# A change to a kernel

A Trainium2 kernel in raw Bass. Each change is traced through the code before it is run; then its result is given, and at the end why.

## The inputs

The reference program's inputs, by name, type and shape:

~~~text
L0_attn_x: float32 [2, 2048, 128]
L0_attn_Wq: float32 [128, 128]
L0_attn_Wk: float32 [128, 128]
L0_attn_Wv: float32 [128, 128]
L0_attn_Wo: float32 [128, 128]
L0_attn_Wf: float32 [16, 128]
L0_attn_delta: float32 [16]
L0_attn_norm_weight: float32 [128]
L0_ffn_Wr: float32 [8, 128]
L0_ffn_W1: float32 [8, 512, 128]
L0_ffn_W2: float32 [8, 128, 512]
L0_ffn_W3: float32 [8, 512, 128]
~~~

## The kernel

This version passes the check below. Parts that the changes do not touch are left out, as marked.

~~~python
from contextlib import ExitStack
import numpy as np
import concourse.bass as bass
from concourse import mybir
F32 = mybir.dt.float32
F16 = mybir.dt.float16
BF16 = mybir.dt.bfloat16
I32 = mybir.dt.int32
ALU = mybir.AluOpType
ACT = mybir.ActivationFunctionType
AX_X = mybir.AxisListType.X
P = 128
BATCH, SEQ, D = 2, 2048, 128
TOK = BATCH * SEQ
NCH = TOK // P
CPB = NCH // BATCH
H, HD = 16, 8
SUB = 64
NS = P // SUB
E, FF = 8, 512
FB = FF // P
R = E - 1
GRP = 4
NGRP = NCH // GRP
NBLK = NCH + R - 1
ROW = D + 1
LN_EPS, RMS_EPS = 1e-5, 1e-6
WS = 64.0
QS = 2.0 * WS
OS = QS * QS * WS
BIG = -1.0e30
DROWS = 3 * H + 3 * NS + SUB
NLB, NSEL = 3 * H, 3 * NS
COLS = {}
_at = 0
for _name, _n in [("ident", P), ("hmask", H), ("smask", NS),
                  ("rank", P), ("ones", P), ("cum", P), ("suffix", P), ("expand", P),
                  ("scan0", R * NCH), ("one7", R), ("order", R), ("fill", NCH), ("blk", NBLK)]:
    COLS[_name] = (_at, _at + _n)
    _at += _n
NCONST = _at
NKEPT = COLS["smask"][1]
def constants():
    k = np.arange(P)[:, None]
    m = np.arange(P)[None, :]
    same = (k // SUB) == (m // SUB)
    c = np.zeros((P, NCONST), np.float32)
    def put(name, v):
        a, b = COLS[name]
        c[:, a:b] = v
# ... lines 51 to 61 left out
    put("hmask", k % H == np.arange(H)[None])
    put("smask", k // SUB == np.arange(NS)[None])
    return c
def decay_constants():
    j = np.arange(P)
    left = np.zeros((NSEL + SUB, P), np.float32)
    for p in range(3):
        for s in range(NS):
            left[p * NS + s] = (j // SUB == s)
    left[NSEL:] = (np.arange(SUB)[:, None] == (j % SUB)[None])
    right = np.zeros((DROWS, H, SUB), np.float32)
    for p in range(3):
        for h in range(H):
            right[p * H + h, h] = -1
    right[NLB + NSEL:] = np.where(np.arange(SUB)[None, None, :] < np.arange(SUB)[:, None, None], BIG, 0)
    def bits(a):
        return (np.ascontiguousarray(a).view(np.uint32) >> 16).astype(np.uint16)
    return bits(left), bits(right.reshape(DROWS, H * SUB))
def build(nc, x, wqkv, wo, wrf, delta, nw, w13, w2, const, dleft, dright, out,
          qk_scr, lb_scr, xsort, ytok):
    dleft, dright = dleft.bitcast(BF16), dright.bitcast(BF16)
    with ExitStack() as ctx:
        def sb(name, shape, dt=F32):
            return ctx.enter_context(nc.sbuf_tensor(name, shape, dt))
        def sem(name):
            return ctx.enter_context(nc.semaphore(name))
        def wait(eng, s, value):
            if isinstance(value, int) and value <= 0:
                return
            eng.wait_ge(s, value)
        def at(eng, value):
            return value if isinstance(value, int) else eng.snap(value)
        def loop(eng, count, body, peel=1, start=0):
            for i in range(start, start + peel):
                body(i)
            if start + peel < count:
                with eng.Fori(start + peel, count) as i:
                    body(i)
        class Region:
            def __init__(self, name, kib):
                self.tensor, self.at, self.size = sb(name, [P, kib * 256]), 0, kib * 256
            def take(self, shape, dt=F32):
                per = 1 if dt in (F32, I32) else 2
                n = int(np.prod(shape[1:]))
                words = -(-n // per)
                a = self.at
                self.at += words
                assert self.at <= self.size, (self.at, self.size)
                v = self.tensor[0:shape[0], a:a + words]
                if dt != F32:
                    v = v.bitcast(dt)
                names = "abcd"[:len(shape) - 1]
                if len(shape) > 2:
                    v = v.rearrange(f"p ({' '.join(names)}) -> p {' '.join(names)}",
                                    **{k: m for k, m in zip(names[1:], shape[2:])})
                return v
            def again(self, at=0):
                self.at = at
        PS = ctx.enter_context(nc.psum_tensor("PS", [P, 8, 512], F32))
        kept_cst = sb("kept_cst", [P, NKEPT])
# ... lines 122 to 129 left out
        sdec = sb("sdec", [P, NCH, H])
        dec = sb("dec", [P, NCH * NS])
        small = sb("small", [P, 12, NCH])
        mean_var = sb("mean_var", [P, 2, GRP, 2])
# ... lines 134 to 147 left out
        Z = Region("Z", 48)
# ... lines 149 to 154 left out
        eq = Z.take([P, NCH, R])
        oh = Z.take([P, NCH, R])
        tt = Z.take([P, R, NCH])
        incl = Z.take([P, R, NCH])
        off = Z.take([P, R, NCH])
        bcmp = Z.take([1, NBLK, R - 1])
        bsum = Z.take([1, NBLK])
        nblk = Z.take([P, 3, R])
        zf = Z.take([P, NCH, H])
        zm = Z.take([P, NCH, H])
        ze = Z.take([P, NCH, H])
        wstage = Z.take([P, 4, 2, FF])
        Z.again()
        qT = Z.take([P, TOK])
        k2 = Z.take([P, NCH, D])
        v_sb = Z.take([P, NCH, D])
        Z.again()
        w2_sb = Z.take([P, E, FB, D])
        def cc(name):
            a, b = COLS[name]
            return kept_cst[:, a:b] if b <= NKEPT else early_cst[:, a - NKEPT:b - NKEPT]
        C = Region("C", 44)
        xnT = C.take([P, 2, GRP * P])
        zero = C.take([P, NBLK, ROW])
        C.again()
        kT = C.take([P, 4, GRP * P])
        parts = C.take([P, 4, GRP, 4, P], F16)
        parts_end = C.at
        lbT = C.take([P, 8 * P])
        lbS = C.take([P, 3, 8 * P], BF16)
        lb_end = C.at
        C.again()
        ebuf = C.take([P, 2, H * SUB // 2])
        state = C.take([P, 2, NS, D])
        kd = C.take([P, 2, D])
        o1 = C.take([P, 2 * D])[:, 0:D]
        pbuf = C.take([P, 2, H * SUB])
        qk_odd = C.take([3 * HD, 2, H * P], F16)
        assert C.at == parts_end
        hid0 = C.take([P, 2, FF])
        v2 = C.take([P, 2, H * NS * HD])
        um = C.take([P, 2, NS, D])
        q_now = C.take([P, 2, P])
        o_sb = C.take([P, 2, D])
        squares = C.take([P, 2, D])
        oT = C.take([P, 2, D])
        late = C.at
        assert late >= lb_end
        qk_even = C.take([3 * HD, 2, H * P], F16)
        qk_st = (qk_even, qk_odd)
        C.again()
        silu = C.take([P, 2, FF])
        hid = C.take([P, 2, FF])
        ysb = C.take([P, 2, D])
        yt = C.take([P, NCH, D])
        C.again(late)
        xrow = C.take([P, 2, ROW])
        xsh = C.take([P, 2, P], F16)
        xsl = C.take([P, 2, P], F16)
        dL = sb("dL", [DROWS, NCH, P], BF16)
        dR = sb("dR", [DROWS, 2, H * SUB], BF16)
        class Sems(dict):
            def __missing__(self, name):
                self[name] = sem(name)
                return self[name]
        S = Sems()
        NCONSTDMA = 4
        lg = PS[:, 2:4, :].rearrange("p b (c n) -> p (b c) n", n=2 * 512 // NCH)
        rank_ps = PS[:, 4, 0:NCH * R].rearrange("p (c e) -> p c e", e=R)
        ntok_ps = PS[:, 4, NCH * R:2 * NCH * R].rearrange("p (c e) -> p e c", e=R)
        def chunk(i, b, k=0):
            return ((b - k) % 2) * CPB + i + (b - k) // 2
        LEAD = 4
        NQ = 4
        def quarter(q):
            return slice(q * NCH // NQ, (q + 1) * NCH // NQ)
        block = ctx.enter_context(nc.Block())
        @block.sync
        def _(sp):
            def load_x(i):
                for u in range(4):
                    gs = bass.ds(at(sp, (4 * i + u) * GRP), GRP)
                    wait(sp, S[f"x_in{u}"], 16 * i)
                    sp.dma_start(x_sb[:, gs, :], x.rearrange("(c p) d -> p c d", p=P)[:, gs, :]
                                 ).then_inc(S[f"x_in{u}"], 16)
            loop(sp, NGRP // 4, load_x)
            def load_w(i):
                for u in range(4):
                    e = at(sp, 4 * i + u)
                    wait(sp, S["w_lo"], 4 * i + u - 3)
                    sp.dma_start(wstage[:, u, :, :], w13[:, bass.ds(e, 1)].rearrange("p o w f -> p (o w) f")
                                 ).then_inc(S[f"stage_in{u}"], 16)
            load_w(0)
            for dst, src in ((w2_first[:], w2[:, 0]), (nw_sb[:], nw), (wo_raw, wo), (wraw, wqkv)):
                sp.dma_start(dst, src).then_inc(S["weights_in"], 16)
            for b in range(2):
                sp.dma_start(dR[0:NLB, b, :], dright[0:NLB, :]).then_inc(S["dstat_in"], 16)
                sp.dma_start(dR[NLB + NSEL:DROWS, b, :], dright[NLB + NSEL:DROWS, :]).then_inc(S["dstat_in"], 16)
            sp.dma_start(dL[NLB:DROWS, :, :], dleft.unsqueeze(1).broadcast_to([NSEL + SUB, NCH, P])
                         ).then_inc(S["dstat_in"], 16)
            load_w(1)
            sp.wait_ge(S["lb_parts"], 3)
            for k in range(4):
                for p in range(3):
                    sp.dma_start(lb_scr[p, 8 * k:8 * k + 8].rearrange("c s h i -> h (c s) i"),
                                 lbS[32 * k:32 * k + H, p, :].rearrange("p (n i) -> p n i", i=SUB)
                                 ).then_inc(S["lb_moved"], 16)
            sp.wait_ge(S["lb_moved"], 16 * 12)
            for p in range(3):
                sp.dma_start(dL[p * H:(p + 1) * H].rearrange("p c (s i) -> p (c s) i", i=SUB),
                             lb_scr[p].rearrange("c s h i -> h (c s) i")).then_inc(S["dl_in"], 16)
            def store_parts(g):
                v = g % 4
                sp.wait_ge(S["qk_hi"], 2 * g + 2)
                sp.wait_ge(S["qk_lo"], 2 * g + 2)
                if g == 4:
                    sp.wait_ge(S["qk_out0"], 16)
                    load_stack(0, 0)
                    for b in range(2):
                        load_exponents(chunk(0, b), b)
                sp.dma_start(qk_scr[g * GRP:(g + 1) * GRP].rearrange("c k r i -> r (c k) i"),
                             parts[:, v].rearrange("p c k i -> p (c k) i")).then_inc(S[f"qk_out{v}"], 16)
            def load_stack(cs, b):
                of_chunk = qk_scr[bass.ds(cs, 1)].rearrange("o k r i -> (o k) r i")
                sp.dma_start(qk_st[b][0:2 * HD], of_chunk.rearrange("(t k) (d h) i -> (k d) t (h i)", k=2, h=H)
                             ).then_inc(S[f"st_in{b}"], 16)
                sp.dma_start(qk_st[b][2 * HD:3 * HD], of_chunk[0::3].rearrange("t (d h) i -> d t (h i)", h=H)
                             ).then_inc(S[f"st_in{b}"], 16)
            def load_exponents(cs, b):
                sp.dma_start(dR[NLB:NLB + NSEL, b, :],
                             lb_scr[:, bass.ds(cs, 1)].rearrange("p o s h i -> (p o) s (h i)")
                             ).then_inc(S[f"dr_in{b}"], 16)
            for g in range(NGRP):
                store_parts(g)
            def load_step(i):
                for b in range(2):
                    n, c = 2 * i + b, chunk(i, b)
                    tok, cs = bass.ds(at(sp, c * P), P), at(sp, c)
                    used, products_used = at(sp, n - 1), at(sp, 2 * n - 2)
                    wait(sp, S["pe_a"], products_used)
                    wait(sp, S["pe_d"], products_used)
                    if isinstance(n, int) and n == 1:
                        for v in range(4):
                            sp.wait_ge(S[f"qk_out{v}"], 16 * (NGRP // 4))
                    if not (isinstance(n, int) and n == 0):
                        load_stack(cs, b)
                    if not (isinstance(n, int) and n < 2):
                        load_exponents(cs, b)
                    if isinstance(n, int) and n == 0:
                        sp.wait_ge(S["lb_moved"], 16 * 12)
                        sp.wait_ge(S["qk_f32"], 2 * NGRP)
                    wait(sp, S["pe_i"], used)
                    sp.dma_start(q_now[:, b, :], qT[:, tok]).then_inc(S[f"q_in{b}"], 16)
            loop(sp, CPB, load_step)
            for b in range(2):
                sp.wait_ge(S[f"scattered{b}"], 16 * CPB)
            sp.wait_ge(S["pe_a"], 2 * NCH - 2)
            def load_rows(i):
                for u in range(2):
                    n = 2 * i + u
                    tok = bass.ds(at(sp, n * P), P)
                    wait(sp, S["xs_ps"], n - 1)
                    wait(sp, S["id_copied"], n - 1)
                    sp.dma_start(xrow[:, u, :], xsort[tok, :]).then_inc(S[f"xrow_in{u}"], 16)
            load_rows(0)
            for b in range(2):
                sp.wait_ge(S[f"q_in{b}"], 16 * CPB)
            sp.dma_start(w2_sb[:, 1:E], w2[:, 1:E]).then_inc(S["w2_in"], 16)
            loop(sp, NBLK // 2, load_rows, peel=0, start=1)
            for u in range(2):
                sp.wait_ge(S[f"y_out{u}"], 16 * (NBLK // 2))
            token_rows = [t[0:TOK].rearrange("(c p) d -> p c d", p=P) for t in (ytok, out)]
            for q in range(NQ):
                sp.dma_start(yt[:, quarter(q)], token_rows[0][:, quarter(q)]).then_inc(S[f"yt_in{q}"], 16)
            for q in range(NQ):
                sp.wait_ge(S["dve_out"], (q + 1) * NCH // NQ)
                sp.dma_start(token_rows[1][:, quarter(q)], yt[:, quarter(q)]).then_inc(S["stored"], 16)
            sp.wait_ge(S["stored"], 16 * NQ)
        @block.gpsimd
        def _(pool):
# ... lines 335 to 341 left out
            def low(i):
                for u in range(2):
                    g = 2 * i + u
                    cols = bass.ds(g * GRP * P, GRP * P)
                    pool.wait_ge(S["xnT_sb"], g + 1)
                    pool.wait_ge(S["xh_ready"], g + 1)
                    pool.tensor_tensor(xl[:, cols], xnT[:, u, :], xh[:, cols], ALU.subtract).then_inc(S["xl_ready"], 1)
            loop(pool, NGRP // 2, low)
            pool.dma_start(xsort.rearrange("(p n) r -> p n r", n=NBLK), zero).then_inc(S["init_out"], 16)
            pool.wait_ge(S["lbT_sb"], 1)
            pool.wait_ge(S["tot_ps"], 1)
            for p in range(2):
                pool.wait_ge(S["lb_parts"], p + 1)
                pool.tensor_tensor(lbT, lbT, lbS[:, p, :], ALU.subtract).then_inc(S["lb_rest"], 1)
            def low_parts():
                def group(i):
                    for v in range(4):
                        g = 4 * i + v
                        cols = bass.ds(g * GRP * P, GRP * P)
                        wait(pool, S[f"qk_out{v}"], 16 * i)
                        for t, src in ((0, qT[:, cols]), (1, kT[:, v, :])):
                            pool.wait_ge(S["qk_hi"], 2 * g + 1 + t)
                            pool.tensor_tensor(parts[:, v, :, 1 + t, :], src.rearrange("p (c i) -> p c i", i=P),
                                               parts[:, v, :, 3 * t, :], ALU.subtract).then_inc(S["qk_lo"], 1)
                loop(pool, NGRP // 4, group)
            pool.wait_ge(S["const_in"], 16 * NCONSTDMA)
            pool.wait_ge(S["init_out"], 16)
            pool.wait_ge(S["slots"], 1)
            def scatter(n):
                b, c = n % 2, chunk(n // 2, n % 2)
                wait(pool, S[f"scattered{b}"], 16 * (n // 2))
                pool.indirect_dma_start(xsort, bass.IndirectOffsetOnAxis(ap=slot_i[:, c:c + 1], axis=0),
                                        rows[:, c, :], None).then_inc(S[f"scattered{b}"], 16)
            for n in range(NCH):
                b, c = n % 2, chunk(n // 2, n % 2)
                if n == 0:
                    low_parts()
                    pool.wait_ge(S["decays"], 3)
                    pool.wait_ge(S["k2_ready"], NGRP)
                    pool.wait_ge(S["v_ready"], NGRP)
                    pool.wait_ge(S["lb_moved"], 16 * 12)
                    pool.wait_ge(S["qk_hi"], 2 * NGRP)
                    pool.wait_ge(S["qk_lo"], 2 * NGRP)
                wait(pool, S["pe_u"], n - 1)
                pool.tensor_tensor(kd[:, b, :].rearrange("p (d h) -> p d h", h=H),
                                   k2[:, c, :].rearrange("p (d h) -> p d h", h=H),
                                   sdec[:, c, :].unsqueeze(1).broadcast_to([P, HD, H]),
                                   ALU.mult).then_inc(S["pool_kd"], 1)
                wait(pool, S["pe_av"], n - 1)
                pool.tensor_tensor(v2[:, b, :].rearrange("p (h s e) -> p h s e", s=NS, e=HD),
                                   v_sb[:, c, :].rearrange("p (h e) -> p h e", e=HD).unsqueeze(2)
                                   .broadcast_to([P, H, NS, HD]),
                                   cc("smask").unsqueeze(1).unsqueeze(3).broadcast_to([P, H, NS, HD]),
                                   ALU.mult).then_inc(S["pool_v2"], 1)
                for k in range(n and n + LEAD, min(n + LEAD + 1, NCH)):
                    scatter(k)
            for n in range(NBLK):
# ... lines 399 to 411 left out
        def _(act):
# ... lines 413 to 416 left out
            def deviation(g):
                gs = slice(g * GRP, (g + 1) * GRP)
                act.wait_ge(S["ln_aggr"], g + 1)
                act.activation(sdv[:, gs], mean_var[:, g % 2, :, 1], ACT.Sqrt, bias=eps_ln).then_inc(S["ln_sd"], 1)
            deviation(0)
            for g in range(NGRP):
                u = g % 2
                if g + 1 < NGRP:
                    deviation(g + 1)
                act.wait_ge(S["xnT_ps"], g + 1)
                wait(act, S["logits_ready"], g - 1)
                wait(act, S["xl_ready"], g - 1)
                act.activation(xnT[:, u, :], PS[:, u, :], ACT.Copy).then_inc(S["xnT_sb"], 1)
                act.activation(xh[:, g * GRP * P:(g + 1) * GRP * P], PS[:, u, :], ACT.Copy).then_inc(S["xh_ready"], 1)
                act.wait_ge(S[f"stage_in{g % 4}"], 16 * (g // 4) + 16)
                act.activation(w13h[:, g, :, 0, :], wstage[:, g % 4, :, :], ACT.Copy, scale=WS).then_inc(S["w_hi"], 1)
            act.wait_ge(S["weights_in"], 16 * 4)
            act.activation(wqh[:], wraw.rearrange("p w d -> p (w d)"), ACT.Copy, scale=WS).then_inc(S["wq_hi"], 1)
            act.wait_ge(S["forget_abs"], 1)
            act.activation(ze, ze, ACT.Exp).then_inc(S["forget_exp"], 1)
            act.wait_ge(S["router_in"], 1)
            act.activation(rexp, rl, ACT.Exp).then_inc(S["router_exp"], 1)
            act.wait_ge(S["forget_exp"], 1)
            act.activation(ze, ze, ACT.Ln, bias=one).then_inc(S["forget_ln"], 1)
            act.wait_ge(S["lbT_ps"], 1)
            act.activation(lbT, PS[:, 0:2, :].rearrange("p b n -> p (b n)"), ACT.Copy).then_inc(S["lbT_sb"], 1)
            act.wait_ge(S["lbT_sb"], 1)
            act.activation(lbS[:, 0, :], lbT, ACT.Copy).then_inc(S["lb_parts"], 1)
            act.wait_ge(S["cum_ps"], 1)
            act.activation(elb[:].rearrange("p c h -> p (c h)"), PS[:, 5, :], ACT.Exp).then_inc(S["decays"], 1)
            act.activation(sdec[:].rearrange("p c h -> p (c h)"), PS[:, 6, :], ACT.Exp).then_inc(S["decays"], 1)
            for p in range(1, 3):
                act.wait_ge(S["lb_rest"], p)
                act.activation(lbS[:, p, :], lbT, ACT.Copy).then_inc(S["lb_parts"], 1)
            act.wait_ge(S["tot_ps"], 1)
            act.activation(dec[:].rearrange("p (k n) -> p k n", k=4), PS[:, 0:4, 0:NCH * NS // 4], ACT.Exp
                           ).then_inc(S["decays"], 1)
            def project(i):
                for v in range(4):
                    g, u = 4 * i + v, v % 2
                    act.wait_ge(S["q_ps"], g + 1)
                    act.activation(qT[:, bass.ds(g * GRP * P, GRP * P)], PS[:, 4 * u, :], ACT.Tanh, scale=0.5 / WS)
                    wait(act, S["qk_hi"], 2 * g - 6)
                    wait(act, S["qk_lo"], 2 * g - 6)
                    act.activation(kT[:, v, :], PS[:, 4 * u + 1, :], ACT.Tanh, scale=0.5 / WS).then_inc(S["qk_tanh"], 1)
                    act.wait_ge(S["kv_ps"], g + 1)
                    kv = PS[:, 4 * u + 2:4 * u + 4, :].rearrange("p b (c n) -> p b c n", n=2 * D)
                    of_group = bass.ds(g * GRP, GRP)
                    act.activation(k2[:, of_group, :].rearrange("p (b c) d -> p b c d", c=2), kv[:, :, :, 0:D], ACT.Tanh,
                                   scale=0.5 / WS).then_inc(S["k_tanh"], 1)
                    act.activation(v_sb[:, of_group, :].rearrange("p (b c) d -> p b c d", c=2),
                                   kv[:, :, :, D:2 * D], ACT.Copy).then_inc(S["v_ready"], 1)
            act.wait_ge(S["xl_ready"], NGRP)
            act.wait_ge(S["init_out"], 16)
            act.wait_ge(S["w_lo"], E)
            act.wait_ge(S["wo_ready"], 1)
            act.wait_ge(S["slots"], 1)
            act.wait_ge(S["blocks_known"], 1)
            loop(act, NGRP // 4, project)
            def attend(i):
                for b in range(2):
                    n = 2 * i + b
                    known = isinstance(n, int)
                    def has(k):
                        return not known or 0 <= n - k < NCH
                    def decays(half):
                        act.wait_ge(S["pe_d"], 2 * n + half + 1)
                        wait(act, S["dve_p"], 2 * n + half - 1)
                        act.activation(ebuf[:, half, :], PS[:, 0, :], ACT.Exp).then_inc(S["act_e"], 1)
                    if has(0):
                        decays(0)
                    if has(3):
                        u = (b - 3) % 2
                        act.wait_ge(S["pe_w"], n - 2)
                        act.wait_ge(S[f"scattered{u}"], 16 * (i + (b - 3) // 2) + 16)
                        act.activation(attn[:, bass.ds(chunk(i, b, 3), 1), :].rearrange("p o d -> p (o d)"),
                                       PS[:, 6 + u, 256:384], ACT.Copy).then_inc(S["act_attn"], 1)
                    if has(0):
                        decays(1)
                        act.wait_ge(S["g_a"], n + 1)
                        wait(act, S["g_y"], n - 1)
                        act.activation(hid0[:, b, :], PS[:, 2, :], ACT.Tanh, scale=0.5 / WS).then_inc(S["g_tanh"], 1)
                    if has(2):
                        wait(act, S["act_ss"], n - 3)
                        act.wait_ge(S["dve_o"], n - 1)
                        act.activation(squares[:, b, :], o_sb[:, b, :], ACT.Square,
                                       accum_out=ssq[:, bass.ds(chunk(i, b, 2), 1)]).then_inc(S["act_ss"], 1)
                        act.wait_ge(S["pe_t"], n - 1)
                        wait(act, S["pe_w"], n - 3)
                        act.activation(oT[:, b, :], PS[:, 4 + b, 384:512], ACT.Copy).then_inc(S["act_ot"], 1)
            act.wait_ge(S["lb_moved"], 16 * 12)
            act.wait_ge(S["qk_lo"], 2 * NGRP)
            act.wait_ge(S["k2_ready"], NGRP)
            def sorted_hi(n, u):
                act.wait_ge(S["xs_ps"], n + 1)
                wait(act, S["f_b"], n - 1)
                wait(act, S["xs_lo"], n - 1)
                act.activation(xsh[:, u, :], PS[:, u, 0:P], ACT.Copy).then_inc(S["xs_hi"], 1)
            loop(act, CPB, attend, peel=2)
            sorted_hi(0, 0)
            sorted_hi(1, 1)
            attend(CPB)
            act.wait_ge(S["pe_w"], NCH)
            act.wait_ge(S["scattered1"], 16 * CPB)
            act.activation(attn[:, NCH - 1, :], PS[:, 7, 256:384], ACT.Copy).then_inc(S["act_attn"], 1)
            def silu_of(n, u):
                act.wait_ge(S["f_a"], n + 1)
                wait(act, S["f_h"], n - 1)
                act.activation(silu[:, u, :], PS[:, 2 + 4 * u, :], ACT.Silu, scale=1.0 / WS).then_inc(S["f_silu"], 1)
            def y_copy(n, u, turn):
                act.wait_ge(S["f_y"], n + 1)
                wait(act, S[f"y_out{u}"], 16 * turn)
                act.activation(ysb[:, u, :], PS[:, 4 + u, 0:D], ACT.Copy).then_inc(S["y_sb"], 1)
            def routed(i):
                for v in range(2):
                    n, u = 2 * i + 1 + v, (1 + v) % 2
                    sorted_hi(n + 1, 1 - u)
                    silu_of(n, u)
                    y_copy(n - 1, 1 - u, i)
# ... lines 536 to 539 left out
            act.activation(sdv, ssq, ACT.Sqrt, scale=1.0 / D, bias=eps_rms).then_inc(S["rms_sd"], 1)
            loop(act, NBLK // 2 - 1, routed, start=1)
            silu_of(NBLK - 1, 1)
            y_copy(NBLK - 2, 0, NBLK // 2 - 1)
            y_copy(NBLK - 1, 1, NBLK // 2 - 1)
        @block.vector
        def _(dve):
            count = {}
            def link(ins, name):
                count[name] = count.get(name, 0) + 1
                ins.then_inc(S[name], 1)
                dve.wait_ge(S[name], count[name])
# ... lines 552 to 554 left out
            dve.memset(lf[:, NCH * H:], 0.0)
            assert NGRP == E
            def statistics(g):
                u = g % 2
# ... lines 559 to 569 left out
            def low_w(e):
                dve.wait_ge(S["w_hi"], e + 1)
                dve.scalar_tensor_tensor(w13h[:, e, :, 1, :], wstage[:, e % 4, :, :], WS, w13h[:, e, :, 0, :],
                                         ALU.mult, ALU.subtract).then_inc(S["w_lo"], 1)
# ... lines 574 to 611 left out
            link(dve.tensor_tensor(eq, eq, cc("order").unsqueeze(1).broadcast_to([P, NCH, R]), ALU.mult), "router")
# ... lines 613 to 644 left out
            def gate(i):
                for v in range(4):
# ... lines 647 to 652 left out
                    dve.wait_ge(S["qk_f32"], 2 * g + 2)
                    wait(dve, S[f"qk_out{v}"], 16 * i)
                    for t, src in ((0, qT[:, cols]), (1, kT[:, v, :])):
                        dve.tensor_copy(parts[:, v, :, 3 * t, :], src.rearrange("p (c i) -> p c i", i=P)
# ... lines 657 to 661 left out
                    dve.scalar_tensor_tensor(keys, keys, 1.0, kv[:, :, :, 0:D], ALU.add, ALU.mult
                                             ).then_inc(S["k2_ready"], 1)
            loop(dve, NGRP // 4, gate)
            dve.wait_ge(S["lb_moved"], 16 * 12)
            dve.wait_ge(S["decays"], 3)
            dve.wait_ge(S["gates"], 2)
            dve.wait_ge(S["qk_lo"], 2 * NGRP)
            link(dve.memset(state[:, :, 0, :], 0.0), "state_zero")
            def finish(i, b):
                n = 2 * i + b
                u, c = (b - 1) % 2, chunk(i, b, 1)
                dve.wait_ge(S["pe_i"], n)
                dve.wait_ge(S["dve_s1"], n)
                dve.scalar_tensor_tensor(state[:, u, 0, :], state[:, u, 1, :], dec[:, bass.ds(c * NS + 1, 1)],
                                         um[:, u, 1, :], ALU.mult, ALU.add).then_inc(S["dve_s0"], 1)
                dve.wait_ge(S["pe_av"], n)
                wait(dve, S["dve_o"], n - 1)
                dve.tensor_tensor(o1.rearrange("p (h d) -> p h d", d=HD),
                                  PS[:, 4 + u, 256:384].rearrange("p (h d) -> p h d", d=HD),
                                  elb[:, bass.ds(c, 1), :].rearrange("p o h -> p (o h)").unsqueeze(2).broadcast_to([P, H, HD]),
                                  ALU.mult).then_inc(S["dve_o1"], 1)
                dve.wait_ge(S["dve_o1"], n)
                wait(dve, S["pe_t"], n - 2)
                wait(dve, S["act_ss"], n - 2)
                av = PS[0:SUB, 4 + u, 0:2 * D].rearrange("p (h s e) -> p h s e", s=NS, e=HD)
                for s in range(NS):
                    tok = slice(s * SUB, (s + 1) * SUB)
                    last = dve.tensor_tensor(o_sb[tok, u, :].rearrange("p (h e) -> p h e", e=HD),
                                             o1[tok, :].rearrange("p (h e) -> p h e", e=HD),
                                             av[:, :, s, :], ALU.add)
                last.then_inc(S["dve_o"], 1)
                dve.wait_ge(S["g_y"], n)
                cx = bass.ds(n - 1, 1)
                x_rows = x_sb[:, cx, :].rearrange("p o d -> p (o d)")
                dve.scalar_tensor_tensor(x_rows, PS[:, 6 + u, 384:512], g0[:, cx], x_rows,
                                         ALU.mult, ALU.add).then_inc(S["dve_y"], 1)
            def attend(i):
                for b in range(2):
                    n, c = 2 * i + b, chunk(i, b)
                    for half in range(2):
                        dve.wait_ge(S["act_e"], 2 * n + half + 1)
                        dve.wait_ge(S["pe_a"], 2 * n + half + 1)
                        wait(dve, S["pe_av"], n - 1)
                        if isinstance(n, int) and n == 0:
                            for v in range(2):
                                dve.wait_ge(S[f"qk_out{v}"], 16 * (NGRP // 4))
                        dve.tensor_tensor(pbuf[:, b, half * 512:(half + 1) * 512], ebuf[:, half, :], PS[:, 1, :],
                                          ALU.mult).then_inc(S["dve_p"], 1)
                    dve.wait_ge(S["g_tanh"], n + 1)
                    dve.scalar_tensor_tensor(hid0[:, b, :], hid0[:, b, :], 1.0, PS[:, 2, :], ALU.add, ALU.mult
                                             ).then_inc(S["g_silu"], 1)
                    dve.wait_ge(S["g_silu"], n + 1)
                    dve.wait_ge(S["g_b"], n + 1)
                    dve.tensor_tensor(hid0[:, b, :], hid0[:, b, :], PS[:, 3, :], ALU.mult).then_inc(S["g_h"], 1)
                    dve.wait_ge(S["pe_u"], n + 1)
                    wait(dve, S["dve_s0"], n - 1)
                    dve.tensor_tensor(um[:, b].rearrange("p s (h e) -> p s h e", e=HD),
                                      PS[:, 6 + b, 0:2 * D].rearrange("p (h s e) -> p s h e", s=NS, e=HD),
                                      cc("hmask").unsqueeze(1).unsqueeze(3).broadcast_to([P, NS, H, HD]),
                                      ALU.mult).then_inc(S["dve_um"], 1)
                    dve.wait_ge(S["dve_um"], n + 1)
                    wait(dve, S["pe_i"], n - 1)
                    dve.scalar_tensor_tensor(state[:, b, 1, :], state[:, b, 0, :], dec[:, bass.ds(c * NS, 1)],
                                             um[:, b, 0, :], ALU.mult, ALU.add).then_inc(S["dve_s1"], 1)
                    if not (isinstance(n, int) and n == 0):
                        finish(i, b)
            def sorted_lo(n, u, turn):
                dve.wait_ge(S[f"xrow_in{u}"], 16 * turn + 16)
                dve.tensor_copy(ids[:, bass.ds(n, 1)], xrow[:, u, D:ROW].bitcast(I32)).then_inc(S["id_copied"], 1)
                dve.wait_ge(S["xs_hi"], n + 1)
                wait(dve, S["f_b"], n - 1)
                dve.tensor_tensor(xsl[:, u, :], PS[:, u, 0:P], xsh[:, u, :], ALU.subtract).then_inc(S["xs_lo"], 1)
            loop(dve, CPB, attend, peel=2)
            sorted_lo(0, 0, 0)
            sorted_lo(1, 1, 0)
            finish(CPB, 0)
            def hidden(n, u):
                dve.wait_ge(S["f_silu"], n + 1)
                dve.wait_ge(S["f_b"], n + 1)
                wait(dve, S["f_y"], n - 1)
                dve.tensor_tensor(hid[:, u, :], silu[:, u, :], PS[:, 3 + 4 * u, :], ALU.mult).then_inc(S["f_h"], 1)
            def routed(i):
                for v in range(2):
                    n, u = 2 * i + 1 + v, (1 + v) % 2
                    sorted_lo(n + 1, 1 - u, i + 1)
                    hidden(n, u)
# ... lines 748 to 750 left out
            dve.reciprocal(rstd, sdv).then_inc(S["rms"], 1)
            loop(dve, NBLK // 2 - 1, routed, peel=0, start=1)
            hidden(NBLK - 1, 1)
            dve.wait_ge(S["x_done"], NCH)
# ... lines 755 to 760 left out
        def _(pe):
            def mm(out_, lhsT, rhs, start=True, stop=True):
                return pe.matmul(out_, lhsT, rhs, start=start, stop=stop)
            def split_product(out_, a_hi, a_lo, b_hi, b_lo):
                mm(out_, a_hi, b_hi, True, False)
                mm(out_, a_hi, b_lo, False, False)
                return mm(out_, a_lo, b_hi, False, True)
# ... lines 768 to 795 left out
            for k in range(4):
                rows_k = slice(32 * k, 32 * k + H)
                last = mm(PS[:, k, 0:NCH * NS // 4], cc("expand")[rows_k],
                          lbT[rows_k, :].rearrange("p (n i) -> p n i", i=SUB)[:, :, SUB - 1])
            last.then_inc(S["tot_ps"], 1)
            pe.wait_ge(S["decays"], 3)
            pe.wait_ge(S["wq_lo"], 1)
            pe.wait_ge(S["xl_ready"], NGRP)
            def project(i):
                for u in range(2):
                    g = 2 * i + u
                    cols = bass.ds(g * GRP * P, GRP * P)
                    if isinstance(g, int) and g == 1:
                        pe.wait_ge(S["slots"], 1)
                    wait(pe, S["qk_f32"], 2 * g - 2)
                    for t in range(2):
                        w = slice(t * D, (t + 1) * D)
                        last = split_product(PS[:, 4 * u + t, :], wqh[:, w], wql[:, w], xh[:, cols], xl[:, cols])
                    last.then_inc(S["q_ps"], 1)
                    wait(pe, S["k2_ready"], g - 1)
                    wait(pe, S["v_ready"], g - 1)
                    for j in range(GRP):
                        tok = bass.ds(g * GRP * P + j * P, P)
                        last = split_product(PS[:, 4 * u + 2 + j // 2, (j % 2) * 2 * D:(j % 2 + 1) * 2 * D],
                                             xh[:, tok], xl[:, tok], wqh[:, D:3 * D], wql[:, D:3 * D])
                    last.then_inc(S["kv_ps"], 1)
            loop(pe, NGRP // 2, project)
            def up(e, w, bank, hi, lo):
                for f in range(FB):
                    cols = slice(f * P, (f + 1) * P)
                    wt = [w13h[:, bass.ds(e, 1), w, part, cols].rearrange("p o f -> p (o f)") for part in range(2)]
                    last = split_product(PS[:, bank, cols], wt[0], wt[1], hi, lo)
                return last
            def down(weights, hidden, out_):
                for f in range(FB):
                    last = mm(out_, hidden[:, f * P:(f + 1) * P], weights[:, f, :], f == 0, f == FB - 1)
                return last
# ... lines 833 to 836 left out
            pe.wait_ge(S["dstat_in"], 16 * 5)
            pe.wait_ge(S["dl_in"], 16 * 3)
            pe.wait_ge(S["weights_in"], 16 * 4)
            pe.wait_ge(S["wo_ready"], 1)
            pe.wait_ge(S["state_zero"], 1)
            def step(i, b):
                n = 2 * i + b
                known = isinstance(n, int)
                def has(k):
                    return not known or 0 <= n - k < NCH
                u = 1 - b
                if has(0):
                    def weights(half):
                        pe.wait_ge(S[f"dr_in{b}"], 16 * i + 16)
                        wait(pe, S["act_e"], 2 * n + half)
                        mm(PS[:, 0, :], dL[:, bass.ds(chunk(i, b), 1), :].rearrange("p o t -> p (o t)"),
                           dR[:, b, half * 512:(half + 1) * 512]).then_inc(S["pe_d"], 1)
                        pe.wait_ge(S[f"st_in{b}"], 32 * i + 32)
                        wait(pe, S["dve_p"], 2 * n + half)
                        for h in range(half * H // 2, (half + 1) * H // 2):
                            for s in range(NS):
                                sub = slice(s * SUB, (s + 1) * SUB)
                                tok = slice(h * P + s * SUB, h * P + (s + 1) * SUB)
                                last = mm(PS[sub, 1, (h % 8) * SUB:(h % 8 + 1) * SUB],
                                          qk_st[b][:, 1, tok], qk_st[b][:, 0, tok])
                        last.then_inc(S["pe_a"], 1)
# ... lines 863 to 873 left out
                if has(0):
# ... lines 875 to 878 left out
                    wait(pe, S["dve_y"], n - 1)
                    mm(PS[:, 6 + b, 0:2 * D], kd[:, b, :], v2[:, b, :]).then_inc(S["pe_u"], 1)
                if has(1):
                    pe.wait_ge(S["dve_s1"], n)
# ... lines 883 to 885 left out
                    pe.wait_ge(S[f"q_in{u}"], 16 * (i + (b - 1) // 2) + 16)
                    for s in range(NS):
                        tok = slice(s * SUB, (s + 1) * SUB)
                        last = mm(PS[tok, 4 + u, 256:384], q_now[:, u, tok], state[:, u, s, :])
                    last.then_inc(S["pe_i"], 1)
                    pe.wait_ge(S["dve_p"], 2 * n)
                    for h in range(H):
                        last = mm(PS[0:SUB, 4 + u, h * NS * HD:(h + 1) * NS * HD],
                                  pbuf[:, u, h * SUB:(h + 1) * SUB], v2[:, u, h * NS * HD:(h + 1) * NS * HD])
                    last.then_inc(S["pe_av"], 1)
                    pe.wait_ge(S["g_h"], n)
# ... lines 897 to 903 left out
            def attend(i):
                for b in range(2):
                    step(i, b)
            def turn_rows(n, u, turn):
                pe.wait_ge(S[f"xrow_in{u}"], 16 * turn + 16)
                wait(pe, S["xs_lo"], n - 1)
                pe.transpose(PS[:, u, 0:P], xrow[:, u, 0:D], cc("ident")).then_inc(S["xs_ps"], 1)
            block_expert = [pe.alloc_register(f"block_expert{k}") for k in range(5)]
            def experts_of(n, count):
                pe.load(block_expert[:count], expert[0:1, bass.ds(n, count)])
                return [pe.snap(reg, min_val=1, max_val=E - 1) for reg in block_expert[:count]]
            def up_routed(n, u, e):
                pe.wait_ge(S["xs_hi"], n + 1)
                pe.wait_ge(S["xs_lo"], n + 1)
                wait(pe, S["f_silu"], n - 1)
                wait(pe, S["f_h"], n - 1)
                for w in range(2):
                    up(e, w, 2 + 4 * u + w, xsh[:, u, :], xsl[:, u, :]).then_inc(S["f_" + "ab"[w]], 1)
            def down_routed(n, u, e):
                pe.wait_ge(S["f_h"], n + 1)
                wait(pe, S["y_sb"], n - 1)
                down(w2_sb[:, bass.ds(e, 1)].rearrange("p o f d -> p (o f) d"), hid[:, u, :], PS[:, 4 + u, 0:D]
                     ).then_inc(S["f_y"], 1)
            loop(pe, CPB, attend, peel=2)
            pe.wait_ge(S["act_e"], 2 * NCH)
            pe.wait_ge(S["dve_p"], 2 * NCH)
            turn_rows(0, 0, 0)
            turn_rows(1, 1, 0)
            step(CPB, 0)
            pe.wait_ge(S["g_h"], NCH)
            up_routed(0, 0, experts_of(0, 1)[0])
            step(CPB, 1)
            pe.wait_ge(S["act_attn"], NCH)
            pe.wait_ge(S["dve_y"], NCH)
            pe.wait_ge(S["w2_in"], 16)
            def routed(i):
                e = experts_of(4 * i, 5)
                for v in range(4):
                    n, u = 4 * i + 1 + v, (1 + v) % 2
                    turn_rows(n + 1, 1 - u, 2 * i + (v + 2) // 2)
                    up_routed(n, u, e[v + 1])
                    down_routed(n - 1, 1 - u, e[v])
            assert (NBLK - 2) % 4 == 0
            loop(pe, (NBLK - 2) // 4, routed)
            e = experts_of(NBLK - 2, 2)
            up_routed(NBLK - 1, 1, e[1])
            down_routed(NBLK - 2, 0, e[0])
            down_routed(NBLK - 1, 1, e[1])
def kernel(L0_attn_x, L0_attn_Wq, L0_attn_Wk, L0_attn_Wv, L0_attn_Wo, L0_attn_Wf, L0_attn_delta,
# ... lines 953 to 956 left out
    arrays = {
        "x": np.ascontiguousarray(L0_attn_x).reshape(TOK, D),
        "wqkv": np.ascontiguousarray(np.stack(
            [np.asarray(w).reshape(H, HD, D).transpose(1, 0, 2).reshape(D, D).T for w in (L0_attn_Wq, L0_attn_Wk)]
            + [np.asarray(L0_attn_Wv).T], 1)),
        "wo": np.ascontiguousarray(np.asarray(L0_attn_Wo).T),
# ... lines 963 to 972 left out
    args = [nc.dram_tensor(n, a.shape, mybir.dt.from_np(a.dtype), kind="ExternalInput").ap() for n, a in arrays.items()]
    args.append(nc.dram_tensor("out", (TOK, D), F32, kind="ExternalOutput").ap())
    for n, shape, dt in (("qk_scr", (NCH, 4, D, P), F16), ("lb_scr", (3, NCH, NS, H, SUB), BF16),
                         ("xsort", (NBLK * P, ROW), F32), ("ytok", (TOK + NBLK * P, D), F32)):
        args.append(nc.dram_tensor(n, shape, dt, kind="Internal").ap())
# ... lines 978 to 981 left out
~~~

## The check

Each version is built for the chip and then run in the instruction-level simulator with its race detector on. The run must end, and the outputs must be finite and agree with the reference within bounds. A version can fail by a data race, a semaphore race, a deadlock, NaN or inf, wrong values, a read of memory that it has not written, or a refusal by the build. The simulator fills memory that was never written with NaN and refuses most reads of bytes that still belong to an earlier tile.

## Change 1, to the kernel above

~~~diff
--- before.py
+++ after.py
@@ -178,6 +178,7 @@
         zero = C.take([P, NBLK, ROW])
         C.again()
         kT = C.take([P, 4, GRP * P])
+        kT_end = C.at
         parts = C.take([P, 4, GRP, 4, P], F16)
         parts_end = C.at
         lbT = C.take([P, 8 * P])
@@ -187,16 +188,19 @@
         ebuf = C.take([P, 2, H * SUB // 2])
         state = C.take([P, 2, NS, D])
         kd = C.take([P, 2, D])
-        o1 = C.take([P, 2 * D])[:, 0:D]
-        pbuf = C.take([P, 2, H * SUB])
+        o1 = C.take([P, D])
+        assert C.at <= kT_end
+        C.again(kT_end)
         qk_odd = C.take([3 * HD, 2, H * P], F16)
-        assert C.at == parts_end
+        assert C.at == kT_end + (parts_end - kT_end) // 2
         hid0 = C.take([P, 2, FF])
-        v2 = C.take([P, 2, H * NS * HD])
         um = C.take([P, 2, NS, D])
-        q_now = C.take([P, 2, P])
         o_sb = C.take([P, 2, D])
         squares = C.take([P, 2, D])
+        assert C.at == parts_end
+        pbuf = C.take([P, 2, H * SUB])
+        v2 = C.take([P, 2, H * NS * HD])
+        q_now = C.take([P, 2, P])
         oT = C.take([P, 2, D])
         late = C.at
         assert late >= lb_end
@@ -253,16 +257,6 @@
             sp.dma_start(dL[NLB:DROWS, :, :], dleft.unsqueeze(1).broadcast_to([NSEL + SUB, NCH, P])
                          ).then_inc(S["dstat_in"], 16)
             load_w(1)
-            sp.wait_ge(S["lb_parts"], 3)
-            for k in range(4):
-                for p in range(3):
-                    sp.dma_start(lb_scr[p, 8 * k:8 * k + 8].rearrange("c s h i -> h (c s) i"),
-                                 lbS[32 * k:32 * k + H, p, :].rearrange("p (n i) -> p n i", i=SUB)
-                                 ).then_inc(S["lb_moved"], 16)
-            sp.wait_ge(S["lb_moved"], 16 * 12)
-            for p in range(3):
-                sp.dma_start(dL[p * H:(p + 1) * H].rearrange("p c (s i) -> p (c s) i", i=SUB),
-                             lb_scr[p].rearrange("c s h i -> h (c s) i")).then_inc(S["dl_in"], 16)
             def store_parts(g):
                 v = g % 4
                 sp.wait_ge(S["qk_hi"], 2 * g + 2)
@@ -272,6 +266,10 @@
                     load_stack(0, 0)
                     for b in range(2):
                         load_exponents(chunk(0, b), b)
+                if g == NGRP - 1:
+                    for v in range(2):
+                        sp.wait_ge(S[f"qk_out{v}"], 16 * (NGRP // 4))
+                    load_stack(chunk(0, 1), 1)
                 sp.dma_start(qk_scr[g * GRP:(g + 1) * GRP].rearrange("c k r i -> r (c k) i"),
                              parts[:, v].rearrange("p c k i -> p (c k) i")).then_inc(S[f"qk_out{v}"], 16)
             def load_stack(cs, b):
@@ -284,8 +282,24 @@
                 sp.dma_start(dR[NLB:NLB + NSEL, b, :],
                              lb_scr[:, bass.ds(cs, 1)].rearrange("p o s h i -> (p o) s (h i)")
                              ).then_inc(S[f"dr_in{b}"], 16)
+            def store_exponents():
+                sp.wait_ge(S["lb_parts"], 3)
+                for k in range(4):
+                    for p in range(3):
+                        sp.dma_start(lb_scr[p, 8 * k:8 * k + 8].rearrange("c s h i -> h (c s) i"),
+                                     lbS[32 * k:32 * k + H, p, :].rearrange("p (n i) -> p n i", i=SUB)
+                                     ).then_inc(S["lb_moved"], 16)
+            def load_exponent_rows():
+                sp.wait_ge(S["lb_moved"], 16 * 12)
+                for p in range(3):
+                    sp.dma_start(dL[p * H:(p + 1) * H].rearrange("p c (s i) -> p (c s) i", i=SUB),
+                                 lb_scr[p].rearrange("c s h i -> h (c s) i")).then_inc(S["dl_in"], 16)
             for g in range(NGRP):
                 store_parts(g)
+                if g == 0:
+                    store_exponents()
+                if g == 1:
+                    load_exponent_rows()
             def load_step(i):
                 for b in range(2):
                     n, c = 2 * i + b, chunk(i, b)
@@ -293,19 +307,18 @@
                     used, products_used = at(sp, n - 1), at(sp, 2 * n - 2)
                     wait(sp, S["pe_a"], products_used)
                     wait(sp, S["pe_d"], products_used)
-                    if isinstance(n, int) and n == 1:
-                        for v in range(4):
+                    if isinstance(n, int) and n == 2:
+                        for v in range(2, 4):
                             sp.wait_ge(S[f"qk_out{v}"], 16 * (NGRP // 4))
-                    if not (isinstance(n, int) and n == 0):
+                    if not (isinstance(n, int) and n < 2):
                         load_stack(cs, b)
-                    if not (isinstance(n, int) and n < 2):
                         load_exponents(cs, b)
                     if isinstance(n, int) and n == 0:
                         sp.wait_ge(S["lb_moved"], 16 * 12)
                         sp.wait_ge(S["qk_f32"], 2 * NGRP)
                     wait(sp, S["pe_i"], used)
                     sp.dma_start(q_now[:, b, :], qT[:, tok]).then_inc(S[f"q_in{b}"], 16)
-            loop(sp, CPB, load_step)
+            loop(sp, CPB, load_step, peel=2)
             for b in range(2):
                 sp.wait_ge(S[f"scattered{b}"], 16 * CPB)
             sp.wait_ge(S["pe_a"], 2 * NCH - 2)
@@ -445,15 +458,18 @@
             act.wait_ge(S["cum_ps"], 1)
             act.activation(elb[:].rearrange("p c h -> p (c h)"), PS[:, 5, :], ACT.Exp).then_inc(S["decays"], 1)
             act.activation(sdec[:].rearrange("p c h -> p (c h)"), PS[:, 6, :], ACT.Exp).then_inc(S["decays"], 1)
-            for p in range(1, 3):
-                act.wait_ge(S["lb_rest"], p)
-                act.activation(lbS[:, p, :], lbT, ACT.Copy).then_inc(S["lb_parts"], 1)
             act.wait_ge(S["tot_ps"], 1)
             act.activation(dec[:].rearrange("p (k n) -> p k n", k=4), PS[:, 0:4, 0:NCH * NS // 4], ACT.Exp
                            ).then_inc(S["decays"], 1)
+            def exponent_part(p):
+                act.wait_ge(S["lb_rest"], p)
+                act.activation(lbS[:, p, :], lbT, ACT.Copy).then_inc(S["lb_parts"], 1)
+            exponent_part(1)
             def project(i):
                 for v in range(4):
                     g, u = 4 * i + v, v % 2
+                    if isinstance(i, int) and g == 1:
+                        exponent_part(2)
                     act.wait_ge(S["q_ps"], g + 1)
                     act.activation(qT[:, bass.ds(g * GRP * P, GRP * P)], PS[:, 4 * u, :], ACT.Tanh, scale=0.5 / WS)
                     wait(act, S["qk_hi"], 2 * g - 6)
@@ -495,6 +511,9 @@
                         decays(1)
                         act.wait_ge(S["g_a"], n + 1)
                         wait(act, S["g_y"], n - 1)
+                        if isinstance(n, int) and n == 0:
+                            for v in range(2, 4):
+                                act.wait_ge(S[f"qk_out{v}"], 16 * (NGRP // 4))
                         act.activation(hid0[:, b, :], PS[:, 2, :], ACT.Tanh, scale=0.5 / WS).then_inc(S["g_tanh"], 1)
                     if has(2):
                         wait(act, S["act_ss"], n - 3)
@@ -702,9 +721,6 @@
                         dve.wait_ge(S["act_e"], 2 * n + half + 1)
                         dve.wait_ge(S["pe_a"], 2 * n + half + 1)
                         wait(dve, S["pe_av"], n - 1)
-                        if isinstance(n, int) and n == 0:
-                            for v in range(2):
-                                dve.wait_ge(S[f"qk_out{v}"], 16 * (NGRP // 4))
                         dve.tensor_tensor(pbuf[:, b, half * 512:(half + 1) * 512], ebuf[:, half, :], PS[:, 1, :],
                                           ALU.mult).then_inc(S["dve_p"], 1)
                     dve.wait_ge(S["g_tanh"], n + 1)
~~~

### Trace

1. Hunks, in order.
 - Region C: `kT_end` is added, `o1` shrinks to 128 words, and `C.again(kT_end)` restarts placement. `pbuf` moves behind `parts_end`, and `v2` and `q_now` shift further back; `hid0`, `um`, `o_sb` and `squares` move into the old `parts` bytes.
 - SP: the `lb_scr` stores and the `dL` loads leave their place before `store_parts`.
 - `store_parts`: at `g == NGRP - 1`, new waits on `qk_out0` and `qk_out1`, then `load_stack(chunk(0, 1), 1)`.
 - SP: `store_exponents` runs after group 0 and `load_exponent_rows` after group 1.
 - `load_step`: the `qk_out` waits move to n=2 for v=2,3 only; stack loads start at n=2; `peel=2`.
 - ACT: `dec` moves ahead of the copies; `exponent_part(1)` runs before project and `exponent_part(2)` at g=1.
 - ACT attend: at n=0, waits on `qk_out2` and `qk_out3`.
 - DVE attend: its waits on `qk_out0` and `qk_out1` go.

2. Layout in words; C holds 44*256 = 11264. `kT` is 0..2048 and `parts` 2048..6144, with v slices 2048..3072, 3072..4096, 4096..5120 and 5120..6144. `lbT` is 6144..7168 and `lbS` 7168..8704. New placement: `ebuf` 0..1024, `state` ..1536, `kd` ..1792, `o1` ..1920, under `kT_end` 2048. Then `qk_odd` 2048..4096, `hid0` ..5120, `um` ..5632, `o_sb` ..5888, `squares` ..6144. Both new equality asserts hold: 4096 = 2048 + 4096/2, and 6144. Then `pbuf` ..8192, `v2` ..8704, `q_now` ..8960, `oT` ..9216, `qk_even` ..11264. The region is filled exactly and every assert holds.

3. Does `pbuf` or `v2` overwrite `lbT`/`lbS` while they are in use? DVE has `dve.wait_ge(S["lb_moved"], 16 * 12)` before attend, and pool has the same wait before its first `v2`. Twelve DMAs increment `lb_moved`, so 192 means that all have landed. They follow `lb_parts` 3, which follows the last read of `lbT`. The removed DVE waits guarded `pbuf` over `parts`, where it no longer lies. Ordered.

4. `hid0` covers slice v=2; `um`, `o_sb` and `squares` cover slice v=3. ACT writes `hid0` at n=0 after `act.wait_ge(S[f"qk_out{v}"], 16 * (NGRP // 4))` for v=2,3. DVE reaches `um` only after `g_tanh`, and `squares` and `o_sb` come later still. The protection is right provided that `qk_out2` and `qk_out3` each reach 32. That count is taken up in step 9.

5. Does the exponent split deadlock? Pool subtracts after `lb_parts` 1 and gives `lb_rest` 1; ACT's `exponent_part(1)` gives `lb_parts` 2; pool then gives `lb_rest` 2 before `low_parts`. ACT at i=0, v=1 (the peeled int) gives `lb_parts` 3. SP after group 0 waits for 3. ACT's g=1 copy needs nothing that SP issues after that wait, so no cycle appears here. `load_exponent_rows` then waits for 192 before it reads `lb_scr`. The exponent loads at g=4 come after that wait too.

6. Is the source of the early stack load ready? `chunk(0, 1)` is 1*16 + 0 = 16, in group 4, stored through v=0. At g=7 `qk_out0` is awaited at 32 (groups 0 and 4), so the DRAM rows are there. The destination `qk_odd` is 2048..4096, slices 0 and 1, whose regular stores are groups 0, 4, 1 and 5. `qk_out1` at 32 covers the latter pair. The intended load is therefore safe in isolation.

7. Which slice does the store after it use? The function by hand:
 - `v = g % 4` gives 3 at g=7.
 - `for v in range(2):` stands in the same Python function and rebinds that local. After the loop v is 1.
 - `load_stack(chunk(0, 1), 1)` issues its DMAs.
 - The next statement is `sp.dma_start(qk_scr[g * GRP:(g + 1) * GRP]..., parts[:, v]...)` with `.then_inc(S[f"qk_out{v}"], 16)`.
 
 With v=1, this DMA reads `parts[:, 1]`, words 3072..4096, not slice 3, and increments `qk_out1`. Groups 0 to 6 keep their own v, because the g==4 branch loops over b.

8. Are the two accesses ordered? `load_stack` writes `qk_odd`, shape [24, 2, 2048] in F16. Its second half, index 1 of the middle dim, occupies words 3072..4096 on partitions 0..23. The following store reads words 3072..4096 on all 128 partitions. They overlap on partitions 0..23. No wait on `st_in1` stands between them; both are merely issued by SP. The Trainium skill, "DMA: Bandwidth & Descriptors", says that two DMAs through one engine or queue are not ordered: a later read can see stale data unless the first one's completion semaphore was awaited. This is an unordered write and read of the same SBUF bytes, present on every schedule.

9. Counts afterwards: `qk_out0` gets 32, `qk_out1` 48 (groups 1, 5 and 7), `qk_out2` 32, `qk_out3` only 16 (group 3). ACT at n=0 waits for `qk_out3` at 32, and SP at n=2 waits for the same. No other printed line increments it, so attention would hang even if the race were overlooked. Group 7's rows in `qk_scr` would hold wrong data as well, but would not be consumed before that hang.

10. Remaining places. `load_step` with n=0 and 1 peeled skips stacks and exponents. Stack 0 and both exponent loads are issued at g=4 and stack 1 at g=7, so the first-trip PE waits `st_in0` 32, `st_in1` 32 and `dr_in{b}` 16 are met. At n=2, `pe_a` ≥ 2 guards the reuse of `qk_even`. `yt` (2304..6400) now covers `o_sb` and `squares`; SP first waits for every `y_out`, which follows the routed work. `dec` reads banks 0..3 after `tot_ps`, and PE's project waits for `decays` 3. Parts of the constants, statistics, gate, step and kernel code are left out; none of them can restore v inside `store_parts`.

11. Weighing: the rebound v produces both faults. The overlapping DMAs at g=7 are issued before any later wait can stall on `qk_out3`, so the data race is met first, with the certain hang behind it. The forecast is a data race between the `qk_odd` load and the mis-indexed `parts[:, 1]` store. A hang is the alternative if the detector were to treat one queue as ordered.

Verdict before the run: it fails with a data race (chance of passing: 2 in 100).

### Result

The version failed with a data race.

~~~text
RaceCondition: Single-core race (core 0)
READ(C) without proper synchronization with prior op WRITE(C) that updates st_in1 to 16, but this READ only waited on st_in1 >= 0. Both are SDMA packets (numbered per (queue, engine) ring, over the whole run, in the order their producers registered them): prior is packets on HWDGE queue of SP (qSPDynamicHW) engines 0,1,2,3,4,5,6,7,8,9,10,11,12,13,14,15 (#51 on engine 0); current is packets on HWDGE queue of SP (qSPDynamicHW) engines 0,1,2,3,4,5,6,7,8,9,10,11,12,13,14,15 (#53 on engine 0): the two DMAs spray these bytes over their engines differently (or the simulator does not know which engine [cut]
Prior Instruction I-139 :  SP DMACopy wait:S[qk_out1]>=32 out=[dt.float16@C_set+4096:[[22528, 16], [2048, 2], [1, 2048]]] in=[dt.float16@qk_scr_set+1048576:[[2048, 16], [32768, 2], [1, 2048]]] queue=qSPDynamicHW mode=Copy oob_is_err=True cce_op=AluOpType.bypass single_packet=False ant_dge_precooked=True  update:S[st_in1]+=16
Current Instruction I-141 :  SP DMACopy out=[dt.float16@qk_scr_set+1835008:[[128, 128], [16384, 16], [1, 128]]] in=[dt.float16@C_set+6144:[[22528, 128], [128, 16], [1, 128]]] queue=qSPDynamicHW mode=Copy oob_is_err=True cce_op=AluOpType.bypass single_packet=False ant_dge_precooked=True  update:S[qk_out1]+=16
~~~

## Trying a fix

Step 7 found it: the loop rebinds `v` to 1. I-139 is the `qk_odd` load that updates `st_in1`; I-141, the group 7 store (`qk_scr_set+1835008`), reads `C_set+6144`, slice 1, and updates `qk_out1`. The waits need a separate loop name; no other printed line rebinds it.

~~~diff
--- before.py
+++ after.py
@@ -268,6 +268,6 @@
                         load_exponents(chunk(0, b), b)
                 if g == NGRP - 1:
-                    for v in range(2):
-                        sp.wait_ge(S[f"qk_out{v}"], 16 * (NGRP // 4))
+                    for b in range(2):
+                        sp.wait_ge(S[f"qk_out{b}"], 16 * (NGRP // 4))
                     load_stack(chunk(0, 1), 1)
                 sp.dma_start(qk_scr[g * GRP:(g + 1) * GRP].rearrange("c k r i -> r (c k) i"),
~~~

With `v` left at 3, the last store reads words 5120..6144, apart from `qk_odd` at 2048..4096, and brings `qk_out3` to 32. All four counts then end at 32, which the waits in ACT and `load_step` ask for. The patch adds no wait or bytes. The remaining risk is a second fault in the new layout or the exponent split; the printed waits order the reused bytes, so a pass is likely. Chance of passing: 90 in 100.

The patched version passed the check.

The pass confirms the cause: with the wait loop on `b`, group 7 stores slice 3 and `qk_out3` can reach 32. This cures the fault; it adds no order and gives up no part of the change. The pass covers the new layout and the exponent split only as a whole, since no hunk was tested alone, and the patched version was not run on a chip. No other printed place needs the mend.

## Why change 1 failed

The deciding rule is in the Trainium skill, "DMA: Bandwidth & Descriptors": a DMA that reads what an earlier DMA writes has to wait for that DMA's completion semaphore, and sharing a queue or an engine does not replace the wait. Before the change `store_parts` never rebound `v`, and SP loaded `qk_odd` only at n=1, after all four `qk_out` waits.

On a chip. The failing version would be harmed too: the transfers are unordered, group 7's rows come from the wrong slice, and `qk_out3` stops at 16 while ACT waits for 32 (not run).

The trace in hindsight. Step 7 decided it by running g=7 by hand; step 8 supplied the overlap, and the message confirms both. Step 9's counts of 32, 48, 32 and 16 hold when recounted. The hang it predicts was not run; the patched version lacks its cause, since `qk_out3` again gets groups 3 and 7. The pass also supports, for the simulator, the layout and the exponent split of steps 2 to 6, taken together. Step 10 touches partly left-out code, but the finding does not rest on it.

To carry over. When a loop is inserted into a Python function that builds instructions, check whether its variable rebinds a local used by later lines, and recompute the buffer slice and semaphore name those lines then select.
